# Attention phase: the causal edge of diagonal tiles is cut on GpSimd after the exponential, in place of a VectorE mask on the scores

A Trainium2 kernel in raw Bass, reviewed for correctness before it was run.

## The reference

~~~python
import numpy as np
import jax
import jax.numpy as jnp
def _softmax(x, axis=-1):
    return jax.nn.softmax(x, axis=axis)
def _gelu(x):
    return jax.nn.gelu(x, approximate=True)
def _silu(x):
    return jax.nn.silu(x)
def _sigmoid(x):
    return jax.nn.sigmoid(x)
def _layernorm(x, axis=-1, eps=1e-05):
    m = jnp.mean(x, axis=axis, keepdims=True)
    v = jnp.var(x, axis=axis, keepdims=True)
    return (x - m) / jnp.sqrt(v + eps)
def _scatter_add(tgt, idx, src, axis=0):
    return tgt.at[idx].add(src)
def _segment_sum(src, seg, n):
    return jax.ops.segment_sum(src, seg, n)
kernel_name = 'mk_seq_preln_d1_jaxref_r4_bbcf32'
def setup_inputs(seed: int=0):
    np.random.seed(seed)
    _w = jnp.asarray
    def _L0_attn_setup():
        import jax, jax.numpy as jnp
        import numpy as np
        B, S, D_IN = (2, 512, 512)
        D_OUT, DL, H = (512, 128, 16)
        DH = D_OUT // H
        key = jax.random.key(seed)
        ks = jax.random.split(key, 20)
        g = lambda k, shp: jax.random.normal(k, shp, dtype=jnp.float32) * 0.02
        return {'x': jax.random.normal(ks[0], (B, S, D_IN), dtype=jnp.float32), 'wq_w': g(ks[1], (D_IN, D_OUT)), 'wq_b': g(ks[2], (D_OUT,)), 'wk_w': g(ks[3], (D_IN, D_OUT)), 'wk_b': g(ks[4], (D_OUT,)), 'wkl_w': g(ks[5], (D_OUT, DL)), 'wkl_b': g(ks[6], (DL,)), 'wv_w': g(ks[7], (D_IN, D_OUT)), 'wv_b': g(ks[8], (D_OUT,)), 'wvl_w': g(ks[9], (D_OUT, DL)), 'wvl_b': g(ks[10], (DL,)), 'upk_w': g(ks[11], (H, DL, DH)), 'upk_b': g(ks[12], (H, DH)), 'upv_w': g(ks[13], (H, DL, DH)), 'upv_b': g(ks[14], (H, DH)), 'wo_w': g(ks[15], (D_OUT, D_OUT)), 'wo_b': g(ks[16], (D_OUT,))}
    _L0_attn_in = _L0_attn_setup()
    def _L0_ffn_setup():
        import jax, jax.numpy as jnp
        import numpy as np
        NUM_EXPERTS = 8
        TOP_K = 2
        ROUTED_SCALE = 1.0
        D_MODEL = 512
        D_FFN = 352
        key = jax.random.key(seed)
        ks = jax.random.split(key, 8)
        s = 0.02
        return {'hidden_states': jax.random.normal(ks[0], (2, 256, D_MODEL), jnp.float32), 'gate_w': jax.random.normal(ks[1], (NUM_EXPERTS, D_MODEL), jnp.float32) * s, 'w_gate': jax.random.normal(ks[2], (NUM_EXPERTS, D_MODEL, D_FFN), jnp.float32) * s, 'w_up': jax.random.normal(ks[3], (NUM_EXPERTS, D_MODEL, D_FFN), jnp.float32) * s, 'w_down': jax.random.normal(ks[4], (NUM_EXPERTS, D_FFN, D_MODEL), jnp.float32) * s, 'sw_gate': jax.random.normal(ks[5], (D_MODEL, D_FFN), jnp.float32) * s, 'sw_up': jax.random.normal(ks[6], (D_MODEL, D_FFN), jnp.float32) * s, 'sw_down': jax.random.normal(ks[7], (D_FFN, D_MODEL), jnp.float32) * s}
    _L0_ffn_in = _L0_ffn_setup()
    _d = {'L0_attn_x': _L0_attn_in['x'], 'L0_attn_wq_w': _L0_attn_in['wq_w'], 'L0_attn_wq_b': _L0_attn_in['wq_b'], 'L0_attn_wk_w': _L0_attn_in['wk_w'], 'L0_attn_wk_b': _L0_attn_in['wk_b'], 'L0_attn_wkl_w': _L0_attn_in['wkl_w'], 'L0_attn_wkl_b': _L0_attn_in['wkl_b'], 'L0_attn_wv_w': _L0_attn_in['wv_w'], 'L0_attn_wv_b': _L0_attn_in['wv_b'], 'L0_attn_wvl_w': _L0_attn_in['wvl_w'], 'L0_attn_wvl_b': _L0_attn_in['wvl_b'], 'L0_attn_upk_w': _L0_attn_in['upk_w'], 'L0_attn_upk_b': _L0_attn_in['upk_b'], 'L0_attn_upv_w': _L0_attn_in['upv_w'], 'L0_attn_upv_b': _L0_attn_in['upv_b'], 'L0_attn_wo_w': _L0_attn_in['wo_w'], 'L0_attn_wo_b': _L0_attn_in['wo_b'], 'L0_ffn_gate_w': _L0_ffn_in['gate_w'], 'L0_ffn_w_gate': _L0_ffn_in['w_gate'], 'L0_ffn_w_up': _L0_ffn_in['w_up'], 'L0_ffn_w_down': _L0_ffn_in['w_down'], 'L0_ffn_sw_gate': _L0_ffn_in['sw_gate'], 'L0_ffn_sw_up': _L0_ffn_in['sw_up'], 'L0_ffn_sw_down': _L0_ffn_in['sw_down']}
    _x0 = _d['L0_attn_x']
    _d['L0_attn_x'] = jax.random.normal(jax.random.fold_in(jax.random.key(seed), 1), (2, 2048, 512), dtype=_x0.dtype)
    del _x0
    return _d
def reference(L0_attn_x, L0_attn_wq_w, L0_attn_wq_b, L0_attn_wk_w, L0_attn_wk_b, L0_attn_wkl_w, L0_attn_wkl_b, L0_attn_wv_w, L0_attn_wv_b, L0_attn_wvl_w, L0_attn_wvl_b, L0_attn_upk_w, L0_attn_upk_b, L0_attn_upv_w, L0_attn_upv_b, L0_attn_wo_w, L0_attn_wo_b, L0_ffn_gate_w, L0_ffn_w_gate, L0_ffn_w_up, L0_ffn_w_down, L0_ffn_sw_gate, L0_ffn_sw_up, L0_ffn_sw_down):
    def _L0_attn_ref(x, wq_w, wq_b, wk_w, wk_b, wkl_w, wkl_b, wv_w, wv_b, wvl_w, wvl_b, upk_w, upk_b, upv_w, upv_b, wo_w, wo_b):
        import jax, jax.numpy as jnp
        import numpy as np
        B, S, D_IN = (2, 512, 512)
        D_OUT, DL, H = (512, 128, 16)
        DH = D_OUT // H
        b, s, _ = x.shape
        k_lat = (x @ wk_w + wk_b) @ wkl_w + wkl_b
        v_lat = (x @ wv_w + wv_b) @ wvl_w + wvl_b
        q = (x @ wq_w + wq_b).reshape(b, s, H, DH).transpose(0, 2, 1, 3)
        k = jnp.einsum('bsl,hld->bhsd', k_lat, upk_w) + upk_b[None, :, None, :]
        v = jnp.einsum('bsl,hld->bhsd', v_lat, upv_w) + upv_b[None, :, None, :]
        scores = jnp.einsum('bhqd,bhkd->bhqk', q, k) / jnp.sqrt(jnp.float32(DH))
        causal = jnp.tril(jnp.ones((s, s), dtype=bool))
        scores = jnp.where(causal[None, None], scores, -jnp.inf)
        attn = jax.nn.softmax(scores, axis=-1)
        out = jnp.einsum('bhqk,bhkd->bhqd', attn, v)
        out = out.transpose(0, 2, 1, 3).reshape(b, s, D_OUT)
        return out @ wo_w + wo_b
    def _L0_ffn_ref(hidden_states, gate_w, w_gate, w_up, w_down, sw_gate, sw_up, sw_down):
        import jax, jax.numpy as jnp
        import numpy as np
        NUM_EXPERTS = 8
        TOP_K = 2
        ROUTED_SCALE = 1.0
        D_MODEL = 512
        D_FFN = 352
        B, S, D = hidden_states.shape
        x = hidden_states.reshape(-1, D)
        T = x.shape[0]
        logits = jnp.einsum('td,ed->te', x.astype(jnp.float32), gate_w)
        probs = jax.nn.softmax(logits, axis=-1)
        topk_w, topk_ids = jax.lax.top_k(probs, TOP_K)
        topk_w = topk_w / jnp.sum(topk_w, axis=-1, keepdims=True)
        gates = jnp.zeros((T, NUM_EXPERTS), jnp.float32).at[jnp.arange(T)[:, None], topk_ids].add(topk_w)
        gates = gates.astype(x.dtype)
        g = jnp.einsum('td,edf->etf', x, w_gate)
        u = jnp.einsum('td,edf->etf', x, w_up)
        h = jax.nn.silu(g) * u
        down = jnp.einsum('etf,efd->etd', h, w_down)
        routed = jnp.einsum('te,etd->td', gates, down)
        routed = routed * ROUTED_SCALE
        shared = jax.nn.silu(x @ sw_gate) * (x @ sw_up) @ sw_down
        out = routed + shared
        return out.reshape(B, S, D)
    x = L0_attn_x
    x = x + _L0_attn_ref(_layernorm(x, axis=-1), L0_attn_wq_w, L0_attn_wq_b, L0_attn_wk_w, L0_attn_wk_b, L0_attn_wkl_w, L0_attn_wkl_b, L0_attn_wv_w, L0_attn_wv_b, L0_attn_wvl_w, L0_attn_wvl_b, L0_attn_upk_w, L0_attn_upk_b, L0_attn_upv_w, L0_attn_upv_b, L0_attn_wo_w, L0_attn_wo_b)
    x = x + _L0_ffn_ref(_layernorm(x, axis=-1), L0_ffn_gate_w, L0_ffn_w_gate, L0_ffn_w_up, L0_ffn_w_down, L0_ffn_sw_gate, L0_ffn_sw_up, L0_ffn_sw_down)
    return x
_drawn_inputs = setup_inputs
def setup_inputs(seed=0):
    import zlib
    import numpy as np
    out = dict(_drawn_inputs(seed))
    spreads = {}
    factors = {'L0_attn_wq_w': 8.0,
     'L0_attn_wq_b': 8.0,
     'L0_attn_wk_w': 8.0,
     'L0_attn_wk_b': 200.0,
     'L0_attn_wkl_w': 8.0,
     'L0_attn_wkl_b': 200.0,
     'L0_attn_wv_w': 8.0,
     'L0_attn_wv_b': 8.0,
     'L0_attn_wvl_w': 8.0,
     'L0_attn_wvl_b': 30.317,
     'L0_attn_upk_w': 8.0,
     'L0_attn_upk_b': 200.0,
     'L0_attn_upv_w': 8.0,
     'L0_attn_upv_b': 48.72,
     'L0_attn_wo_w': 5.837,
     'L0_attn_wo_b': 81.669,
     'L0_ffn_gate_w': 8.0,
     'L0_ffn_w_gate': 8.0,
     'L0_ffn_w_up': 8.0,
     'L0_ffn_w_down': 8.0,
     'L0_ffn_sw_gate': 8.0,
     'L0_ffn_sw_up': 8.0,
     'L0_ffn_sw_down': 8.0}
    for name, (base, spread) in spreads.items():
        noise = np.random.default_rng([zlib.crc32(name.encode()), seed]).standard_normal(out[name].shape)
        drawn = base * np.exp(spread * noise) if base else spread * noise
        out[name] = jnp.asarray(drawn.astype(out[name].dtype))
    for name, factor in factors.items():
        out[name] = (out[name] * factor).astype(out[name].dtype)
    return out
~~~

## The kernel before

This version passed the check below.

Parts that the change does not touch are left out, as marked.

~~~python
import math
from contextlib import ExitStack
import concourse.bass as bass
from concourse import mybir
F32 = mybir.dt.float32
F32R = mybir.dt.float32r
BF16 = mybir.dt.bfloat16
I32 = mybir.dt.int32
U32 = mybir.dt.uint32
ALU = mybir.AluOpType
ACT = mybir.ActivationFunctionType
AX = mybir.AxisListType
P = 128
BATCH, SEQ, D = 2, 2048, 512
T = BATCH * SEQ
H, DH, DL = 16, 32, 128
KD = D // P
CH = 512
NCH = T // CH
CPB = SEQ // CH
TPC = CH // P
EPS = 1e-5
EULER = 2.718281828459045
POS, CNT = 64, 128
E = 8
F = 352
FS = [(0, P), (P, P), (2 * P, F - 2 * P)]
NF = len(FS)
NT = T // P
SLOTS = 512
UNIT = SLOTS // 2
UNITS = (2 * T + E * (UNIT - 1)) // UNIT
WHOLES = 2 * T // SLOTS
HALVES = UNITS - 2 * WHOLES
NB = WHOLES + HALVES
TPB = SLOTS // P
TILES = [2 if b >= 4 and b % 3 == 1 else 4 for b in range(NB)]
ABOVE = [sum(TILES[:b]) for b in range(NB + 1)]
SPOT = [TILES[:b].count(TPB) if TILES[b] == TPB else WHOLES + TILES[:b].count(TPB // 2) for b in range(NB)]
PLACES = E * T + NB * SLOTS
RUN = 87
class Alloc:
    def __init__(self, nc, ctx):
        self.nc, self.ctx = nc, ctx
    def sb(self, name, shape, dt=F32):
        return self.ctx.enter_context(self.nc.sbuf_tensor(name, shape, dt))
    def bank(self, name, cols=512, dt=F32):
        return self.ctx.enter_context(self.nc.psum_tensor(name, [P, cols], dt))
    def sem(self, name):
        return self.ctx.enter_context(self.nc.semaphore(name))
# ... lines 51 to 61 left out
def make_identity(g, ident, s_made, count):
    g.memset(ident[:], 0.0).then_inc(s_made, 1)
    g.wait_ge(s_made, count + 1)
    g.affine_select(out=ident[:], in_=ident[:], compare_op=ALU.not_equal, fill=1.0, base=0,
                    pattern=[[-1, P]], channel_multiplier=1).then_inc(s_made, 1)
def phase_project(nc, x, w, scratch):
    with ExitStack() as ctx:
# ... lines 69 to 118 left out
        NP = 2 + KD + KD + TPC
        L0, K0, V0 = KD, 2 + KD, 2 + 2 * KD
        with nc.Block() as block:
# ... lines 122 to 153 left out
            def _(g):
                make_identity(g, ident, s_id, 0)
                g.memset(mhalf[:], -0.5).then_inc(s_vare, 1)
                def chunk(c, first=False):
# ... lines 158 to 160 left out
                    g.wait_ge(s_var, c * TPC + TPC)
                    g.tensor_scalar(vare[:], mv[:, :, 1], EPS, None, ALU.add).then_inc(s_vare, 1)
                    g.wait_ge(s_vare, c + 2)
                    g.tensor_tensor(rstd[:], vare[:], mhalf[:], ALU.pow).then_inc(s_rstd, 1)
# ... lines 165 to 210 left out
            def _(v):
# ... lines 212 to 231 left out
                def low(c, js):
                    for j in js:
                        if j < V0:
                            v.wait_ge(s_hi, c * V0 + j + 1)
                            dst, hi, bias = (
                                (ql[:, j], qh[:, j], bcol[:, 0, j:j + 1]) if j < L0 else
                                (ll[:, j - L0], lh[:, j - L0], bcol[:, 4, 2 + j - L0:3 + j - L0]) if j < K0 else
                                (kl[:, j - K0], kh[:, j - K0], bcol[:, 3, j - K0:j - K0 + 1]))
                            ins = v.scalar_tensor_tensor(out=dst, in0=ob[j % 4][:], scalar=bias, in1=f32(hi), op0=ALU.add, op1=ALU.subtract)
                        else:
                            if j == V0 and c:
                                v.wait_ge(s_vst, c * 16)
                            v.wait_ge(s_mm, c * NP + j + 1)
                            ins = v.tensor_tensor(vo[:, j - V0], ob[j % 4][:], vb[:], ALU.add)
                        ins.then_inc(s_out, 1)
                stats(0)
# ... lines 248 to 261 left out
                v.wait_ge(s_fold, 3)
                v.tensor_tensor(bcol[:, 4, 2:4], ob[2][:, 0:2], bcol[:, 4, 0:2], ALU.add).then_inc(s_split, 1)
                v.wait_ge(s_split, 4)
                low(0, range(L0, K0))
# ... lines 266 to 275 left out
                low(NCH - 1, range(NP))
            @block.tensor
            def _(pe):
                def turn_weights():
# ... lines 280 to 349 left out
GPB = H // 4
NG = BATCH * GPB
HG = 4
PAIRS = 2
NQ = SEQ // CH
SCALE = 1.0 / DH ** 0.5
ORDER = ((0, 1, 2, 3), (0, 1, 4, 2, 5, 3, 6, 7), (0, 1, 2, 8, 3, 4, 9, 5, 6, 10, 7, 11),
         (0, 1, 2, 12, 3, 4, 5, 13, 6, 7, 8, 14, 9, 10, 11, 15))
ONES_TILES = ((0, 1, 2, 3), (2, 6, 7), (2, 9, 6, 10, 11), (2, 4, 13, 8, 14, 15))
POOL_TILES = tuple(tuple(kt for kt in ORDER[q] if kt not in ONES_TILES[q]) for q in range(NQ))
FINISH = (2, 4, 4, 2)
KRING = 6
def attention_steps():
    units = [(it, q) for it in range(NG) for q in range(NQ)]
    steps, first_step = [], []
    for u, (it, q) in enumerate(units):
        first_step.append(len(steps))
        steps += [(u, q, kt, p) for kt in ORDER[q] for p in range(PAIRS)]
    first_step.append(len(steps))
    return units, steps, first_step
def steps_to_leave(j):
    return PAIRS * (1 + max(ORDER[NQ - 1].index(kt) for kt in range(TPC * j, TPC * (j + 1))))
def key_chunk_before(it, j):
    before = NQ * it + j - KRING
    return divmod(before, NQ) if before >= 0 else None
def attention_plan(units, steps, first_step):
    stream, pending, turn_at = [], None, {}
    for u, (it, q) in enumerate(units):
        items = [("max", u, t, h, c) for t in range(TPC) for h in range(HG) for c in range(q + 1)]
        lag = 4
# ... lines 380 to 392 left out
    def room(n):
        u, q, kt, p = steps[n]
        width = CH - max(kt - TPC * q, 0) * P
        work = 2 * max(width, 2 * P) + 100 * (kt >= TPC * q)
# ... lines 397 to 405 left out
    rooms = [0]
    for n in range(len(steps)):
        rooms.append(rooms[-1] + room(n))
    released = []
    for u, (it, q) in enumerate(units):
        at = 0
        if it:
# ... lines 413 to 419 left out
    upto, pos = [], start
    for n in range(len(steps)):
        slope = 0.0
        for u in range(len(units)):
# ... lines 424 to 433 left out
    turn_step = {}
    for n in range(len(steps)):
        for i in range(upto[n - 1] if n else start, upto[n]):
            if stream[i][0] == "turn":
# ... lines 438 to 458 left out
    return loads
def batch_rows(scratch, name, b):
    return scratch[name][b * CPB:(b + 1) * CPB].rearrange("c h t -> (c h) t")
def phase_attention(nc, x, w, scratch, ahead, keep):
    units, steps, first_step = attention_steps()
    stream, start, upto, turn_at, turn_step = attention_plan(units, steps, first_step)
    NS, NU = len(steps), len(units)
    NPB, NST, NMX = 8, 3, 3
    KR = HG * DH - DH
    MROW = KR
    maxes_before = [0]
    for what in stream:
        maxes_before.append(maxes_before[-1] + (what[0] == "max"))
    pool_ops, one_ops = [], []
    for n, (u, q, kt, p) in enumerate(steps):
        if kt in POOL_TILES[q]:
            if kt != POOL_TILES[q][0]:
                pool_ops.append(n)
        elif p:
            one_ops.append(n)
    summed = [u for u, (it, q) in enumerate(units) if POOL_TILES[q]]
    def masked(n):
        u, q, kt, p = steps[n]
        return TPC * PAIRS * u + PAIRS * (kt - TPC * q) + p
    def item_shares(n):
        here, there = upto[n - 1] if n else start, upto[n]
        return [here + (there - here) * k // 3 for k in range(4)]
    def pool_count(n):
        u, q, kt, p = steps[n]
        if kt == POOL_TILES[q][0]:
            n += PAIRS * (ORDER[q].index(POOL_TILES[q][1]) - ORDER[q].index(POOL_TILES[q][0]))
        return pool_ops.index(n) + 1
    def pool_total(u):
        return sum(n < first_step[u + 1] for n in pool_ops)
    def ones_count(n):
        return one_ops.index(n + 1 - steps[n][3]) + 1
    def ones_total(u):
        return sum(n < first_step[u + 1] for n in one_ops)
    def key_slot(it, j):
        return (NQ * it + j) % KRING
    def unit_ending(n, offset):
        for u in range(NU):
            if first_step[u + 1] + (offset[units[u][1]] if isinstance(offset, tuple) else offset) == n:
                return u
        return None
    with ExitStack() as ctx:
        al = Alloc(nc, ctx)
        ident = keep["ident"]
        ones = al.sb("b_ones", [P, DH])
        qb = al.sb("b_q", [MROW + 1, HG, SEQ], F32R)
        kb = al.sb("b_k", [MROW + 1, HG, KRING * CH], F32R)
        vbuf = al.sb("b_v", [P, SEQ // P, HG * DH])
        pt = [al.sb(f"b_pt{n}", [P, 2, CH]) for n in range(NPB)]
        acc = [al.sb(f"b_acc{n}", [P, HG, CH]) for n in range(2)]
        mpart = [al.sb(f"b_mpart{n}", [P, TPC, HG, NQ]) for n in range(2)]
        mt = [al.sb(f"b_mt{n}", [P, TPC, MROW + 1]) for n in range(2)]
        rows = [al.sb(f"b_rows{n}", [MROW + 1, CH], F32R) for n in range(2)]
        ost = [al.sb(f"b_ost{n}", [P, CH]) for n in range(2)]
        sst = [al.sb(f"b_sst{n}", [P, CH]) for n in range(2)]
        sooner = al.sb("b_sooner", [P, P])
        later = al.sb("b_later", [P, CH])
        unread = [al.sb(f"b_unread{n}", [P, CH], mybir.dt.bfloat16) for n in range(NMX)]
        stb = al.bank("b_st", NST * CH)[:].rearrange("k (n q) -> k n q", n=NST)
        mxb = [al.bank(f"b_mx{n}") for n in range(NMX)]
        ob, sb = al.bank("b_ob"), al.bank("b_sb")
        sums, rsum = al.sb("b_sums", [CPB * H, CH]), al.sb("b_rsum", [CPB * H, CH])
        s_cst = al.sem("b_constants_made")
        s_set = al.sem("b_buffers_set")
        s_ahead = al.sem("b_weights_in")
        s_sum = al.sem("b_sums_in")
        s_rec = al.sem("b_reciprocals_made")
        s_rst = al.sem("b_reciprocals_stored")
        s_first = al.sem("b_chunk_in")
        s_q = [al.sem(f"b_q{j}_in") for j in range(NQ)]
        s_k = [[al.sem(f"b_k{j}_in{n}") for n in range(2)] for j in range(NQ)]
        s_v = [al.sem(f"b_v{j}_in") for j in range(NQ)]
        s_item = al.sem("b_item_made")
        s_red = al.sem("b_partial_max")
        s_mcol = al.sem("b_max_columns")
        s_turn = al.sem("b_max_rows")
        s_row = [al.sem(f"b_row{j}_in") for j in range(NQ)]
        s_st = al.sem("b_scores_made")
        s_msk = al.sem("b_scores_masked")
        s_exp = al.sem("b_exp_made")
        s_pv = al.sem("b_values_used")
        s_one = al.sem("b_ones_used")
        s_add = al.sem("b_pool_added")
        s_fin = al.sem("b_sums_finished")
        s_oev = al.sem("b_out_read")
        s_sev = al.sem("b_sums_read")
        s_ost = [al.sem(f"b_out_stored{n}") for n in range(2)]
        s_sst = [al.sem(f"b_sums_stored{n}") for n in range(2)]
        NCST = 7
        NSET = 3
        with nc.Block() as block:
            @block.gpsimd
            def _(g):
                make_identity(g, ident, s_cst, 0)
                g.memset(sooner[:], 0.0).then_inc(s_cst, 1)
                g.wait_ge(s_cst, 3)
                g.affine_select(out=sooner[:], in_=sooner[:], compare_op=ALU.is_ge, fill=-1e30, base=0,
                                pattern=[[1, P]], channel_multiplier=-1).then_inc(s_cst, 1)
                g.memset(ones[:], 1.0).then_inc(s_cst, 1)
                g.memset(later[:], 0.0).then_inc(s_cst, 1)
                g.wait_ge(s_cst, 6)
                g.affine_select(out=later[:, CH - P:], in_=later[:, CH - P:], compare_op=ALU.is_ge, fill=-1e30, base=0,
                                pattern=[[-1, P]], channel_multiplier=1).then_inc(s_cst, 1)
                for i, n in enumerate(pool_ops):
                    u, q, kt, p = steps[n]
                    f = summed.index(u)
                    out = acc[f % 2][:, 2 * p:2 * p + 2]
                    lo = max(kt - TPC * q, 0) * P
                    so_far = out
                    if kt == POOL_TILES[q][1]:
                        so_far = pt[(n - PAIRS * (ORDER[q].index(kt) - ORDER[q].index(POOL_TILES[q][0]))) % NPB][:]
                        if f >= 2:
                            g.wait_ge(s_fin, f - 1)
                    else:
                        g.wait_ge(s_add, i - 1)
                    g.wait_ge(s_exp, 2 * n + 2)
                    if kt == POOL_TILES[q][1]:
                        assert lo == 0
                    g.tensor_tensor(out[:, :, lo:], so_far[:, :, lo:], pt[n % NPB][:, :, lo:], ALU.add).then_inc(s_add, 1)
            @block.sync
            def _(sp):
                def load_q(it, j):
                    b, g = divmod(it, GPB)
                    for n, name in enumerate(("qh", "ql", "qh")):
                        src = scratch[name][b * CPB + j, g * P:(g + 1) * P, :].rearrange("(h d) t -> d h t", h=HG)
                        sp.dma_start(f32(qb[n * DH:(n + 1) * DH, :, j * CH:(j + 1) * CH]), src).then_inc(s_q[j], 16)
                def load_k(it, j):
                    b, g = divmod(it, GPB)
                    at = key_slot(it, j) * CH
                    for n, name in enumerate(("kh", "kh", "kl")):
                        src = scratch[name][b * CPB + j, g * P:(g + 1) * P, :].rearrange("(h d) t -> d h t", h=HG)
                        sp.dma_start(f32(kb[n * DH:(n + 1) * DH, :, at:at + CH]), src).then_inc(s_k[j][it % 2], 16)
                def load_v(it, j):
                    b, g = divmod(it, GPB)
                    src = scratch["v"][b * CPB + j, :, g * P:(g + 1) * P].rearrange("(t k) d -> k t d", k=P)
                    sp.dma_start(vbuf[:, TPC * j:TPC * (j + 1), :], src).then_inc(s_v[j], 16)
                def turn_rows(u):
                    it, q = units[u]
                    sp.wait_ge(s_turn, u + 1)
                    src = f32(rows[u % 2][0:MROW + 1:DH, :])
                    sp.dma_start(f32(qb[MROW:MROW + 1, :, q * CH:(q + 1) * CH]), src).then_inc(s_row[q], 16)
# ... lines 604 to 629 left out
                turn_rows(0)
                for n in range(NS):
                    u, q, kt, p = steps[n]
                    it = units[u][0]
                    if n and n == first_step[u]:
                        jt, j = units[u - 1]
                        if jt + 1 < NG:
                            sp.wait_ge(s_st, 2 * n)
                            load_q(jt + 1, j)
                        later = NQ * jt + j + KRING
                        if j == NQ - 1 and later < NG * NQ:
                            load_k(*divmod(later, NQ))
                    for j in range(NQ - 1):
                        if q == NQ - 1 and n == first_step[u] + steps_to_leave(j) and NQ * it + j + KRING < NG * NQ:
                            sp.wait_ge(s_st, 2 * n)
                            load_k(*divmod(NQ * it + j + KRING, NQ))
                    for s in range(NU):
# ... lines 647 to 649 left out
                    if at >= 0:
                        vu, vq, vkt, vp = steps[at]
                        for j in range(NQ):
                            if vq == NQ - 1 and at + 1 == first_step[vu] + steps_to_leave(j) and units[vu][0] + 1 < NG:
# ... lines 654 to 679 left out
                for k in range(2):
                    sp.wait_ge(s_ost[k], 16 * NU // 2)
                    sp.wait_ge(s_sst[k], 16 * NU // 2)
            @block.vector
            def _(v):
                def partial_max(i):
                    _, u, t, h, c = stream[i]
                    q = units[u][1]
                    w = min(CH, (TPC * q + t + 1) * P - c * CH)
                    v.wait_ge(s_item, i + 1)
                    part = mpart[u % 2][:, t, h, c:c + 1]
                    if c == q:
                        v.tensor_tensor_reduce(unread[i % NMX][:, 0:w], mxb[i % NMX][:, 0:w], later[:, CH - w:], 1.0, -3e38,
                                               ALU.add, ALU.max, part).then_inc(s_red, 1)
                    else:
                        v.tensor_reduce(part, mxb[i % NMX][:, 0:w], AX.X, ALU.max).then_inc(s_red, 1)
                    if (t, h, c) == (TPC - 1, HG - 1, q):
                        v.wait_ge(s_red, maxes_before[i + 1])
                        v.tensor_reduce(mt[u % 2][:, :, 0:MROW + 1:DH], mpart[u % 2][:, :, :, 0:q + 1],
                                        AX.X, ALU.max, negate=True).then_inc(s_mcol, 1)
                v.memset(f32(kb[MROW:MROW + 1]), 1.0).then_inc(s_set, 1)
                for n in range(2):
                    v.memset(mt[n][:], 0.0).then_inc(s_set, 1)
                v.wait_ge(s_set, NSET)
                v.wait_ge(s_cst, NCST)
                for i in range(start):
                    if stream[i][0] == "max":
                        partial_max(i)
                def mask(n):
                    u, q, kt, p = steps[n]
                    d = kt - TPC * q
                    b0 = 2 * n % NST
                    v.wait_ge(s_st, 2 * n + 2)
                    if b0 + 1 < NST:
                        block = stb[:, b0:b0 + 2, d * P:(d + 1) * P]
                        v.tensor_tensor(block, block, sooner[:].unsqueeze(1).to_broadcast([P, 2, P]), ALU.add).then_inc(s_msk, 1)
                    else:
                        for b in (b0, 0):
                            block = stb[:, b, d * P:(d + 1) * P]
                            ins = v.tensor_tensor(block, block, sooner[:], ALU.add)
                        ins.then_inc(s_msk, 1)
                for n in range(NS):
                    here, _, some, there = item_shares(n)
                    for i in range(here, some):
                        if stream[i][0] == "max":
                            partial_max(i)
                    if steps[n][2] >= TPC * steps[n][1]:
                        mask(n)
                    for i in range(some, there):
                        if stream[i][0] == "max":
                            partial_max(i)
                    if n == first_step[NQ * NG - 2]:
                        v.wait_ge(s_sum, 16)
                        v.reciprocal(rsum[:], sums[:]).then_inc(s_rec, 1)
            @block.scalar
            def _(act):
                def exps(n):
                    u, q, kt, p = steps[n]
                    lo = max(kt - TPC * q, 0) * P
                    before = n - NPB
                    if before >= 0:
                        act.wait_ge(s_pv, before // 2 + 1)
                        if steps[before][2] in POOL_TILES[steps[before][1]]:
                            act.wait_ge(s_add, pool_count(before))
                        else:
                            act.wait_ge(s_one, ones_count(before))
                    for j in range(2):
                        if kt >= TPC * q:
                            act.wait_ge(s_msk, masked(n) + 1)
                        else:
                            act.wait_ge(s_st, 2 * n + j + 1)
                        act.activation(pt[n % NPB][:, j, lo:], stb[:, (2 * n + j) % NST, lo:], ACT.Exp, scale=SCALE).then_inc(s_exp, 1)
                def copy_rows(u):
                    act.wait_ge(s_item, turn_at[u] + 1)
                    if u >= 2:
                        act.wait_ge(s_row[units[u - 2][1]], 16 * (units[u - 2][0] + 1))
                    act.activation(rows[u % 2][:], mxb[turn_at[u] % NMX][0:MROW + 1, :], ACT.Copy).then_inc(s_turn, 1)
                def read_out(u):
                    act.wait_ge(s_pv, first_step[u + 1] // 2)
                    if u >= 2:
                        act.wait_ge(s_ost[u % 2], 16 * (u // 2))
                    act.activation(ost[u % 2][:], ob[:], ACT.Copy).then_inc(s_oev, 1)
                def read_sums(u):
                    if u in summed:
                        act.wait_ge(s_fin, summed.index(u) + 1)
                    else:
                        act.wait_ge(s_one, ones_total(u))
                    if u >= 2:
                        act.wait_ge(s_sst[u % 2], 16 * (u // 2))
                    act.activation(sst[u % 2][:], sb[:], ACT.Copy).then_inc(s_sev, 1)
                copy_rows(0)
                for n in range(NS):
                    for u in range(NU):
                        if turn_step.get(u) == n:
# ... lines 774 to 782 left out
                read_sums(NU - 1)
            @block.tensor
            def _(pe):
                def item(i):
# ... lines 787 to 808 left out
                        for t in range(TPC):
                            ins = pe.transpose(bank[0:MROW + 1, t * P:(t + 1) * P], mt[u % 2][:, t, :], ident[:])
                        ins.then_inc(s_item, 1)
                def score(n, j):
                    u, q, kt, p = steps[n]
                    it = units[u][0]
                    d = kt - TPC * q
                    lo = min(max(d, 0) * P, 2 * P)
                    if 2 * n + j >= NST:
                        pe.wait_ge(s_exp, 2 * n + j - NST + 1)
                    if n == first_step[u] and j == 0:
                        pe.wait_ge(s_row[q], 16 * (it + 1))
                    at = key_slot(it, kt // TPC) * CH + kt % TPC * P
                    h = 2 * p + j
                    pe.matmul(stb[:, (2 * n + j) % NST, lo:], kb[:, h, at:at + P],
                              qb[:, h, q * CH + lo:(q + 1) * CH], start=True, stop=True).then_inc(s_st, 1)
                def values(m):
                    u, q, kt, _ = steps[2 * m]
                    it = units[u][0]
                    lo = max(kt - TPC * q, 0) * P
                    pe.wait_ge(s_exp, 4 * m + 4)
                    if kt == ORDER[q][0] and u:
                        pe.wait_ge(s_oev, u)
                    if q == kt // TPC and kt % TPC == 0:
                        pe.wait_ge(s_v[q], 16 * (it + 1))
                    for h in range(HG):
                        ins = pe.matmul(ob[h * DH:(h + 1) * DH, lo:], vbuf[:, kt, h * DH:(h + 1) * DH],
                                        pt[(2 * m + h // 2) % NPB][:, h % 2, lo:],
                                        start=(kt == ORDER[q][0]), stop=(kt == ORDER[q][-1]))
                    ins.then_inc(s_pv, 1)
                def count_ones(m):
                    u, q, kt, _ = steps[2 * m]
                    if kt in POOL_TILES[q]:
                        return
                    lo = max(kt - TPC * q, 0) * P
                    begin = ONES_TILES[q][0]
                    if kt == begin and u:
                        pe.wait_ge(s_sev, u)
                    for h in range(HG):
                        ins = pe.matmul(sb[h * DH:(h + 1) * DH, lo:], ones[:],
                                        pt[(2 * m + h // 2) % NPB][:, h % 2, lo:],
                                        start=(kt == begin), stop=(kt == ORDER[q][-1] and not POOL_TILES[q]))
                    ins.then_inc(s_one, 1)
                def finish(u):
                    pe.wait_ge(s_add, pool_total(u))
                    for h in range(HG):
                        ins = pe.matmul(sb[h * DH:(h + 1) * DH, :], ones[:], acc[summed.index(u) % 2][:, h],
                                        start=False, stop=True)
                    ins.then_inc(s_fin, 1)
                pe.wait_ge(s_cst, NCST)
                pe.wait_ge(s_set, NSET)
                for i in range(start):
                    item(i)
                for n in range(NS):
                    here, *some = item_shares(n)
                    score(n, 0)
# ... lines 865 to 876 left out
                    if done is not None and done in summed:
                        finish(done)
                values(NS // 2 - 1)
                count_ones(NS // 2 - 2)
                count_ones(NS // 2 - 1)
                finish(NU - 1)
class FfnRaw:
# ... lines 884 to 934 left out
def phase_shared(nc, x, w, scratch, ahead, keep, begun):
    with ExitStack() as ctx:
# ... lines 937 to 966 left out
        both = al.sb("c_both", [P, TPC, E], BF16)
        sooner = [al.sb(f"c_sooner{n}", [P, TPC, E], BF16) for n in range(2)]
        above, all_ones = al.sb("c_above", [P, P], BF16), al.sb("c_all_ones", [P, P], BF16)
        euler, gap, ex = al.sb("c_euler", [P, TPC]), al.sb("c_gap", [P, TPC]), al.sb("c_ex", [P, TPC])
# ... lines 971 to 976 left out
        NG = 2 * E
# ... lines 978 to 990 left out
        s_vpass, s_gpass, s_ppass = al.sem("c_vector_passed"), al.sem("c_pool_passed"), al.sem("c_tensor_passed")
        s_cst = al.sem("c_constants_made")
        s_wh = al.sem("c_weights_high")
        s_wl = al.sem("c_weights_low")
# ... lines 995 to 1037 left out
        NRC = 26
        with nc.Block() as block:
            @block.sync
            def _(sp):
                sp.dma_start(sums[:], batch_rows(scratch, "sums", 1)).then_inc(s_sum, 16)
# ... lines 1043 to 1066 left out
                run = scratch["table"].rearrange("(r p k) c -> p r (k c)", p=P, k=RUN)
                fill = pads[:].rearrange("p k c -> p (k c)").unsqueeze(1).to_broadcast([P, PLACES // (P * RUN), 3 * RUN])
                sp.dma_start(run, fill).then_inc(s_pad, 16)
                store_rows(0)
                for c in range(NCH - 2):
# ... lines 1072 to 1079 left out
                for sem in (s_xst, s_ast):
                    sp.wait_ge(sem, NCH * 16)
            @block.gpsimd
            def _(g):
                g.memset(mhalf[:], -0.5).then_inc(s_cst, 1)
                def normalize(c, first=False):
                    if not first:
# ... lines 1087 to 1092 left out
                    for t in range(TPC):
                        ins = g.tensor_tensor(xw[:, t], xin[:, t], wob[:], ALU.add)
                    ins.then_inc(s_xw, 1)
                def deviation(c):
                    wait_apart(g, s_var, c * TPC + TPC, s_gpass)
                    g.tensor_scalar(vare[:], mv[:, :, 1], EPS, None, ALU.add).then_inc(s_vare, 1)
                    g.wait_ge(s_vare, c + 1)
                    g.tensor_tensor(rstd[:], vare[:], mhalf[:], ALU.pow).then_inc(s_rstd, 1)
                def route_constants():
                    with nc.allow_low_precision(reason="integers below 2^24, ones and zeros in bf16"):
                        g.memset(all_ones[:], 1.0).then_inc(s_rc, 1)
                        g.memset(above[:], 1.0).then_inc(s_rc, 1)
                        g.memset(sooner[0][:, 0], 0.0).then_inc(s_rc, 1)
                        g.memset(euler[:], EULER).then_inc(s_rc, 1)
                        g.memset(scan_ones[:], 1.0).then_inc(s_rc, 1)
                        g.memset(pads[:], 0).then_inc(s_rc, 1)
                        kw = dict(allow_small_or_imprecise_dtypes=True)
                        g.iota(rank[:], [[0, TPC], [-1, E]], base=E, channel_multiplier=0, **kw).then_inc(s_rc, 1)
                        g.iota(region[:], [[0, TPC], [T, E]], base=0, channel_multiplier=0, **kw).then_inc(s_rc, 1)
                        g.iota(starts[:], [[-UNIT, 2], [0, E], [SLOTS, T // SLOTS]], base=UNIT, channel_multiplier=0, **kw).then_inc(s_rc, 1)
                        g.iota(spot[:, 0:WHOLES], [[1, WHOLES]], base=0, channel_multiplier=0, **kw).then_inc(s_rc, 1)
                        g.iota(lone[:], [[1, HALVES + 1]], base=2 * WHOLES, channel_multiplier=0, **kw).then_inc(s_rc, 1)
                        g.iota(paired[:], [[1, (HALVES + 1) // 2], [0, 2]], base=WHOLES, channel_multiplier=0, **kw).then_inc(s_rc, 1)
                        g.iota(second[:], [[0, (HALVES + 1) // 2], [1, 2]], base=0, channel_multiplier=0, **kw).then_inc(s_rc, 1)
                        for row, usual, odd, final in ((leap, T // SLOTS, -(E - 1) * (T // SLOTS), T // SLOTS), (turn, 1, -(E - 1), 0)):
                            g.memset(row[:, 0:E - 1], usual).then_inc(s_rc, 1)
                            g.memset(row[:, E - 1:E], odd).then_inc(s_rc, 1)
                            g.memset(row[:, E:NG - 1], usual).then_inc(s_rc, 1)
                            g.memset(row[:, NG - 1:NG], final).then_inc(s_rc, 1)
                        g.iota(tok[:], [[P, NT]], base=0, channel_multiplier=1, **kw).then_inc(s_rc, 1)
                        g.wait_ge(s_rc, NRC - 4)
                        g.affine_select(out=above[:], in_=above[:], compare_op=ALU.is_gt, fill=0.0, base=0,
                                        pattern=[[1, P]], channel_multiplier=-1).then_inc(s_rc, 1)
                        g.memset(pads[:, :, 1], T).then_inc(s_rc, 1)
                        for n in range(2):
                            g.tensor_copy(entry[:, :, n, :, 0:2],
                                          tok[:].rearrange("p (c t) -> p c t", c=NCH).unsqueeze(3).to_broadcast([P, NCH, TPC, 2])).then_inc(s_rc, 1)
                def second_weight(c):
                    g.wait_ge(s_gap, c + 1)
# ... lines 1132 to 1134 left out
                def place_entries(c):
# ... lines 1136 to 1138 left out
                    for n in range(2):
                        for t in range(TPC):
                            at = bass.IndirectOffsetOnAxis(ap=slot[:, c, n, t:t + 1], axis=0)
                            g.indirect_dma_start(out=scratch["table"], in_=entry[:, c, n, t, :], out_offset=at,
                                                 in_offset=None).then_inc(s_sc, 16)
                g.wait_ge(s_cst, 1)
                normalize(0, first=True)
                deviation(0)
# ... lines 1147 to 1216 left out
            def _(v):
# ... lines 1218 to 1242 left out
                def count_choices(c):
                    with nc.allow_low_precision(reason="counts of at most 32 in bf16"):
                        then(v.tensor_tensor(both[:], oh2[:, 0], oh2[:, 1], ALU.add))
                        for t in range(TPC - 1):
                            then(v.tensor_tensor(sooner[c % 2][:, t + 1], sooner[c % 2][:, t], both[:, t], ALU.add))
                        v.tensor_tensor(sooner[1 - c % 2][:, 0], sooner[c % 2][:, TPC - 1], both[:, TPC - 1], ALU.add).then_inc(s_both, 1)
                def residual(c, first=False):
                    v.wait_ge(s_xw, c + 1)
                    if not first:
                        v.wait_ge(s_x1k, c)
                    for t in range(TPC):
                        v.wait_ge(s_at, c * TPC + t + 1)
                        v.tensor_tensor(x1[:, t], ab[t % 2][:], xw[:, t], ALU.add).then_inc(s_x1, 1)
                        v.wait_ge(s_x1, c * TPC + t + 1)
                        v.bn_stats(st[:, t], x1[:, t]).then_inc(s_stat, 1)
# ... lines 1258 to 1290 left out
                def add_shared(c, ts, first=False):
# ... lines 1292 to 1294 left out
                    for t in ts:
                        v.wait_ge(s_dn, c * TPC + t + 1)
                        v.tensor_tensor(acc[:, t], fb[(2 * NF + t) % 5][:], x1k[:, t], ALU.add).then_inc(s_acc, 1)
                v.tensor_tensor(on[:], oin[:], rin[:], ALU.mult).then_inc(s_on, 1)
                v.wait_ge(s_wh, 1)
# ... lines 1300 to 1386 left out
            def _(pe):
                NFB = 2 * NF + TPC
# ... lines 1389 to 1418 left out
                def positions(c):
# ... lines 1420 to 1423 left out
                    pe.matmul(out, above[:], both[:].rearrange("p t e -> p (t e)"), start=True, stop=False)
                    pe.matmul(out, all_ones[:], sooner[c % 2][:].rearrange("p t e -> p (t e)"), start=False, stop=True).then_inc(s_pos, 1)
                def counts():
                    pe.wait_ge(s_both, NCH)
                    pe.matmul(lb[:, CNT:CNT + E], all_ones[:], sooner[NCH % 2][:, 0], start=True, stop=True).then_inc(s_cnt, 1)
                def hidden(c, f, first=False, both=range(2)):
                    for which in both:
# ... lines 1431 to 1499 left out
def phase_experts(nc, keep, w, scratch, begun, out):
    with ExitStack() as ctx:
# ... lines 1502 to 1512 left out
        WP = 4
# ... lines 1514 to 1537 left out
        with nc.Block() as block:
# ... lines 1539 to 1601 left out
            def _(v):
# ... lines 1603 to 1616 left out
                def step(b, n, first, last):
# ... lines 1618 to 1624 left out
                    for t in range(TILES[b]):
                        v.wait_ge(s_dn, ABOVE[b] + t + 1)
                        v.scalar_tensor_tensor(out=rows[n][:, t], in0=down_bank(b, t)[:], scalar=keep["entry"][:, b, t, 2:3].bitcast(F32),
                                               in1=rows[n][:, t], op0=ALU.mult, op1=ALU.add).then_inc(s_y, 1)
                over_blocks(step)
            @block.tensor
# ... lines 1631 to 1661 left out
INS = ['L0_attn_x', 'L0_attn_wq_w', 'L0_attn_wq_b', 'L0_attn_wk_w', 'L0_attn_wk_b', 'L0_attn_wkl_w', 'L0_attn_wkl_b',
# ... lines 1663 to 1665 left out
def program(nc, ins, out):
# ... lines 1667 to 1669 left out
    def dram(name, shape, dt=F32):
        return nc.dram_tensor(name, shape, dt, kind="Internal").ap()
# ... lines 1672 to 1697 left out
_OUTS = [((BATCH, SEQ, D), 'float32')]
def kernel(**inputs):
# ... lines 1700 to 1705 left out
    for name in INS:
        a = _np.ascontiguousarray(inputs[name])
        arrays[f"in_{name}_dram"] = a
        ins[name] = nc.dram_tensor(f"in_{name}_dram", a.shape, _mybir.dt.from_np(a.dtype), kind="ExternalInput").ap()
    shape, dtype = _OUTS[0]
    out = nc.dram_tensor("out_0_dram", shape, _mybir.dt.from_np(_np.dtype(dtype)), kind="ExternalOutput").ap()
# ... lines 1712 to 1715 left out
~~~

## The change

The change takes the causal mask of the diagonal tiles off VectorE and out of the path between score matmul and exponential. ScalarE now exponentiates each score bank as soon as its matmul is done, and GpSimd then zeroes the entries above the diagonal in the probability tile with an in-place `affine_select`. A new semaphore `s_cut` holds the value matmuls and the GpSimd running sums until the edge is cut. The mask tile `sooner` and semaphore `s_msk` disappear, and VectorE keeps the row-maximum work.

~~~diff
--- before.py
+++ after.py
@@ -476,11 +476,9 @@
                 pool_ops.append(n)
         elif p:
             one_ops.append(n)
     summed = [u for u, (it, q) in enumerate(units) if POOL_TILES[q]]
-    def masked(n):
-        u, q, kt, p = steps[n]
-        return TPC * PAIRS * u + PAIRS * (kt - TPC * q) + p
+    edges = [n for n, (u, q, kt, p) in enumerate(steps) if kt >= TPC * q]
     def item_shares(n):
         here, there = upto[n - 1] if n else start, upto[n]
         return [here + (there - here) * k // 3 for k in range(4)]
     def pool_count(n):
@@ -514,9 +512,8 @@
         mt = [al.sb(f"b_mt{n}", [P, TPC, MROW + 1]) for n in range(2)]
         rows = [al.sb(f"b_rows{n}", [MROW + 1, CH], F32R) for n in range(2)]
         ost = [al.sb(f"b_ost{n}", [P, CH]) for n in range(2)]
         sst = [al.sb(f"b_sst{n}", [P, CH]) for n in range(2)]
-        sooner = al.sb("b_sooner", [P, P])
         later = al.sb("b_later", [P, CH])
         unread = [al.sb(f"b_unread{n}", [P, CH], mybir.dt.bfloat16) for n in range(NMX)]
         stb = al.bank("b_st", NST * CH)[:].rearrange("k (n q) -> k n q", n=NST)
         mxb = [al.bank(f"b_mx{n}") for n in range(NMX)]
@@ -537,9 +534,9 @@
         s_mcol = al.sem("b_max_columns")
         s_turn = al.sem("b_max_rows")
         s_row = [al.sem(f"b_row{j}_in") for j in range(NQ)]
         s_st = al.sem("b_scores_made")
-        s_msk = al.sem("b_scores_masked")
+        s_cut = al.sem("b_edges_cut")
         s_exp = al.sem("b_exp_made")
         s_pv = al.sem("b_values_used")
         s_one = al.sem("b_ones_used")
         s_add = al.sem("b_pool_added")
@@ -547,25 +544,29 @@
         s_oev = al.sem("b_out_read")
         s_sev = al.sem("b_sums_read")
         s_ost = [al.sem(f"b_out_stored{n}") for n in range(2)]
         s_sst = [al.sem(f"b_sums_stored{n}") for n in range(2)]
-        NCST = 7
+        NCST = 5
         NSET = 3
         with nc.Block() as block:
             @block.gpsimd
             def _(g):
                 make_identity(g, ident, s_cst, 0)
-                g.memset(sooner[:], 0.0).then_inc(s_cst, 1)
-                g.wait_ge(s_cst, 3)
-                g.affine_select(out=sooner[:], in_=sooner[:], compare_op=ALU.is_ge, fill=-1e30, base=0,
-                                pattern=[[1, P]], channel_multiplier=-1).then_inc(s_cst, 1)
                 g.memset(ones[:], 1.0).then_inc(s_cst, 1)
                 g.memset(later[:], 0.0).then_inc(s_cst, 1)
-                g.wait_ge(s_cst, 6)
+                g.wait_ge(s_cst, 4)
                 g.affine_select(out=later[:, CH - P:], in_=later[:, CH - P:], compare_op=ALU.is_ge, fill=-1e30, base=0,
                                 pattern=[[-1, P]], channel_multiplier=1).then_inc(s_cst, 1)
-                for i, n in enumerate(pool_ops):
+                def cut(n):
                     u, q, kt, p = steps[n]
+                    d = kt - TPC * q
+                    g.wait_ge(s_exp, 2 * n + 2)
+                    edge = pt[n % NPB][:, :, d * P:(d + 1) * P]
+                    g.affine_select(out=edge, in_=edge, compare_op=ALU.is_ge, fill=0.0, base=0,
+                                    pattern=[[0, 2], [1, P]], channel_multiplier=-1).then_inc(s_cut, 1)
+                def add(n):
+                    u, q, kt, p = steps[n]
+                    i = pool_ops.index(n)
                     f = summed.index(u)
                     out = acc[f % 2][:, 2 * p:2 * p + 2]
                     lo = max(kt - TPC * q, 0) * P
                     so_far = out
@@ -575,11 +576,18 @@
                             g.wait_ge(s_fin, f - 1)
                     else:
                         g.wait_ge(s_add, i - 1)
                     g.wait_ge(s_exp, 2 * n + 2)
+                    if n in edges:
+                        g.wait_ge(s_cut, edges.index(n) + 1)
                     if kt == POOL_TILES[q][1]:
                         assert lo == 0
                     g.tensor_tensor(out[:, :, lo:], so_far[:, :, lo:], pt[n % NPB][:, :, lo:], ALU.add).then_inc(s_add, 1)
+                for n in range(NS + 1):
+                    if n in edges:
+                        cut(n)
+                    if n - 1 in pool_ops:
+                        add(n - 1)
             @block.sync
             def _(sp):
                 def load_q(it, j):
                     b, g = divmod(it, GPB)
@@ -704,28 +712,13 @@
                 v.wait_ge(s_cst, NCST)
                 for i in range(start):
                     if stream[i][0] == "max":
                         partial_max(i)
-                def mask(n):
-                    u, q, kt, p = steps[n]
-                    d = kt - TPC * q
-                    b0 = 2 * n % NST
-                    v.wait_ge(s_st, 2 * n + 2)
-                    if b0 + 1 < NST:
-                        block = stb[:, b0:b0 + 2, d * P:(d + 1) * P]
-                        v.tensor_tensor(block, block, sooner[:].unsqueeze(1).to_broadcast([P, 2, P]), ALU.add).then_inc(s_msk, 1)
-                    else:
-                        for b in (b0, 0):
-                            block = stb[:, b, d * P:(d + 1) * P]
-                            ins = v.tensor_tensor(block, block, sooner[:], ALU.add)
-                        ins.then_inc(s_msk, 1)
                 for n in range(NS):
                     here, _, some, there = item_shares(n)
                     for i in range(here, some):
                         if stream[i][0] == "max":
                             partial_max(i)
-                    if steps[n][2] >= TPC * steps[n][1]:
-                        mask(n)
                     for i in range(some, there):
                         if stream[i][0] == "max":
                             partial_max(i)
                     if n == first_step[NQ * NG - 2]:
@@ -743,12 +736,9 @@
                             act.wait_ge(s_add, pool_count(before))
                         else:
                             act.wait_ge(s_one, ones_count(before))
                     for j in range(2):
-                        if kt >= TPC * q:
-                            act.wait_ge(s_msk, masked(n) + 1)
-                        else:
-                            act.wait_ge(s_st, 2 * n + j + 1)
+                        act.wait_ge(s_st, 2 * n + j + 1)
                         act.activation(pt[n % NPB][:, j, lo:], stb[:, (2 * n + j) % NST, lo:], ACT.Exp, scale=SCALE).then_inc(s_exp, 1)
                 def copy_rows(u):
                     act.wait_ge(s_item, turn_at[u] + 1)
                     if u >= 2:
@@ -826,8 +816,10 @@
                     u, q, kt, _ = steps[2 * m]
                     it = units[u][0]
                     lo = max(kt - TPC * q, 0) * P
                     pe.wait_ge(s_exp, 4 * m + 4)
+                    if 2 * m + 1 in edges:
+                        pe.wait_ge(s_cut, edges.index(2 * m + 1) + 1)
                     if kt == ORDER[q][0] and u:
                         pe.wait_ge(s_oev, u)
                     if q == kt // TPC and kt % TPC == 0:
                         pe.wait_ge(s_v[q], 16 * (it + 1))
~~~

## The check

The check is the build for the chip, then a run in the instruction-level simulator with its race detector on. The run must end, and the outputs must be finite and agree with the reference within bounds. The ways it can end:

A. it passes
B. a data race: two accesses to the same memory (SBUF, PSUM or DRAM) that nothing orders, a PSUM bank conflict among them
C. a semaphore race: a wait that different increments can meet, or an increment or clear that is not ordered with a wait and can change what the wait sees
D. deadlock or hang: instructions wait on each other for ever, whether the build finds the cycle, the simulator stops, or the run times out
E. NaN or inf turns up in an output or on the way
F. wrong values: finite, but they differ from the reference by more than the check allows
G. a read of memory that was never written or still holds another tile's data, or an access out of bounds
H. the build refuses the kernel: no space, an operand or instruction that the hardware rules do not allow, or a check of the builder such as low-precision accumulation
I. the chip stops the program with an error

## The review, before the run

**Constants.** `make_identity` gives 2 increments, `ones` the third, `later` the fourth. `wait_ge(s_cst, 4)` then precedes the last `affine_select`, so `NCST = 5` matches. Safe.

**Mask geometry.** `pattern=[[0, 2], [1, P]], channel_multiplier=-1` evaluates to query column minus key partition. `is_ge` keeps query ≥ key, identically for both heads. The block `d*P:(d+1)*P` is the first one that `lo` admits. Safe.

**`pt` readers.**
- `values(m)` waits on `edges.index(2 * m + 1) + 1`. Steps 2m and 2m+1 share one `kt`, and GpSimd cuts in order, so both are covered.
- `count_ones` has no wait of its own for `pt`. It already relied on an earlier `values` for `s_exp`, and it inherits the cut the same way.
- `add(n)` waits on `s_cut`. Its `so_far` tile is always key tile 0 of q ≥ 1, never an edge.

**`pt` reuse.** `exps(n)` waits on `s_pv` for step n−8, and that increment follows PE's wait on `s_cut`. It also waits on `s_add` or `s_one`. No overwrite races a cut.

**PSUM scores.** ScalarE waits on `s_st` for `2 * n + j + 1`. `score` reuses a bank only after `s_exp` counts the exponential three scores back. VectorE no longer touches these banks, so there are fewer conflicts than before.

**Deadlock.** `add(n)` is now issued behind `cut(n+1)`, which needs `exps(n+1)`. That exponential needs buffers from step n−7. `pool_count` can push its add to step n−5, still ahead on GpSimd. The `s_fin` wait refers to two summed units back, and PE issues that finish well before the current unit. `finish` waits on adds whose following cut is still inside the ended unit (q = 3: add 29, cut 30 of 32 steps). No cycle.

**Counts.** 32 units × 8 edges = 256 increments of `s_cut`; the largest wait is 256. The `pool_ops` order is unchanged, and `range(NS + 1)` reaches every add.

**Numerics, the doubtful place.** The subtracted maximum covers causal keys only: `partial_max` adds `later` (−1e30) on the diagonal chunk. Formerly the future scores also got −1e30 before the exponential, giving 0. Now `act.activation(..., ACT.Exp, scale=SCALE)` sees raw future scores minus a maximum that does not bound them.

Magnitudes follow from the input factors, with weights of std 0.16:
- q has std 0.16·√512 ≈ 3.6.
- The key part that varies with the token is 3.62 after `wk`, 13.1 after `wkl`, and ×0.16·√128 = 1.81 after `upk`, so about 23.7.
- A scaled score therefore varies over keys with std about 3.62·23.7 ≈ 86. The large key biases shift every key of a query alike and cancel.

Query 0 has the single allowed key 0. Each of its 127 future keys in the tile exceeds that maximum by a difference of std about 121. The fp32 exponential overflows above 88.7, which is 0.73 sigma, or about 23% of entries. That is roughly 30 infinities in one column of one head, repeated over 16 heads and two batches, with more from the next queries.

`exps` thus writes +inf into `pt`, starting with the first diagonal tile. `affine_select` with `fill=0.0` would replace those entries if it is a true select, and every reader waits for it. The final output could then be right. But the intermediate write is non-finite. A simulator that checks instruction results stops at that activation, and a multiply-style select would turn inf·0 into NaN. No clamp stands before the exponential.

The least trusted place is the activation on edge tiles, now that its argument has no upper bound.

A 0.17, B 0.03, C 0.01, D 0.02, E 0.73, F 0.02, G 0.01, H 0.01, I 0.00

Forecast: E.

## The result

The version produced NaN or inf.

~~~text
NonfiniteError: dt.float32@b_st_set:[[1536, 128], [1, 512]]_acted has 102 nonfinite elements, 0.1556396484375%
~~~

## Why

**The fault.** The exponential now runs on diagonal tiles before anything has removed the future keys, and the subtracted row maximum does not bound those keys.

**Where the maximum comes from.** On the diagonal chunk, `partial_max` adds `later[:, CH - w:]`, whose last 128 columns hold -1e30 wherever the key lies after the query. The maximum therefore covers causal keys only. It goes through `mt` and `rows` into row `MROW` of `qb`, and meets the ones in row `MROW` of `kb` inside the score matmul. What reaches `stb` is score minus causal maximum.

**What the removed lines did.** The old `mask(n)` added `sooner` (-1e30 where the key lies after the query) to the diagonal block in PSUM, and ScalarE waited on `s_msk` before its exponential. A future key then became 0. For its scores the changed `exps` waits only on `act.wait_ge(s_st, 2 * n + j + 1)` (its other waits guard the reuse of `pt`) and applies `ACT.Exp` to the raw difference. `affine_select` with `fill=0.0` comes only afterwards.

**The arithmetic.** With the input factors, a scaled score varies over keys with a standard deviation of about 86. Query 0 has one causal key, so its 127 future keys in the tile differ from the maximum with a standard deviation of about 121. The fp32 exponential overflows above about 88.7, which gives an estimated 30 overflows for query 0. The next three queries give very roughly 14, 8 and 6, and the tail falls off from there. The estimate has the same order as the reported 102.

**The message.** It names `b_st` as input, 128 partitions by 512 columns, and the suffix `_acted`. 102 of 65,536 elements is 0.1556%, as printed. The full width means `lo` is 0: a non-edge tile, whose keys are all causal and so bounded by the maximum, or an edge with `d` equal to 0. Later query chunks have over 500 causal keys behind their maximum, so 102 overflows point to a q = 0 unit. In unit 0 the full-width activations are steps 0 and 1, both with `kt` 0. No offset is printed, so the bank and head are not known. The message also does not say whether the elements are inf or NaN. Finite scores and an unbounded exponential point to +inf.

**The repair.** None is shown. The smallest one the evidence supports is to put the mask back in front of the exponential: `sooner` with its two `s_cst` increments and its wait, the wait before the `affine_select` on `later` back at `g.wait_ge(s_cst, 6)`, `NCST = 7`, `mask(n)` and its call, `s_msk`, `masked`, and the wait in `exps`. Those lines passed in the version before. Combined with this version's other lines, the repair is not run. It cures the cause, because no overflowing argument reaches `ACT.Exp`. The `cut` and its `s_cut` waits would then be redundant.

A cap on the edge scores before the exponential, with the later cut kept, would also bound the values (not run). Widening the maximum to future keys is no cure: a row whose causal scores lie more than about 100 below a future key would underflow to a sum near zero.

**Not settled.** The new semaphore, the order of `cut` and `add` on GpSimd, and the final values are untested by this result, since the check stopped at the activation.

## On a chip

The evidence does not settle whether a chip would give a wrong result. By the code, the overflowing entries lie exactly where `affine_select` writes 0.0, and the value matmuls and the GpSimd adds wait on `s_cut`, so a true select would discard them, and of this fault only the checker's objection would remain. Nothing shown states how GpSimd's select treats inf, and if it multiplied by a mask, inf times 0 would put NaN into `pt`.

## The review in hindsight

The forecast was right, and for the right cause. The deciding step was to ask what the subtracted maximum covers: "The subtracted maximum covers causal keys only". The review then put numbers on the gap with the input factors instead of assuming the scores were small. It also kept apart the final output, which might survive the cut, and the intermediate write, which is non-finite.

Its estimate of "roughly 30 infinities" for the first query, "with more from the next queries", agrees in order with the 102 in the message.

Its findings on deadlock, counts and buffer reuse are neither confirmed nor refuted, because the run stopped at an exponential.

## What to carry to other kernels

When a mask moves from before an exponential to after it, check which entries the subtracted maximum covers. If it covers only the kept entries, the dropped ones have no upper bound and can overflow, even though a later instruction overwrites them. Estimate the spread of the scores from the actual input scales and compare it with about 88, the limit of the fp32 exponential. The first rows of a causal mask deserve the closest look, because their maximum is taken over the fewest keys.
